# Two-stage splitting of the sweep-2 weights into words, with the prefetch and left-sum schedule of the first two sweep-2 trips

A Trainium2 kernel in Tile, reviewed for correctness before it was run.

## The reference

~~~python
import numpy as np
import jax
import jax.numpy as jnp
def _softmax(x, axis=-1):
    return jax.nn.softmax(x, axis=axis)
def _gelu(x):
    return jax.nn.gelu(x, approximate=True)
def _silu(x):
    return jax.nn.silu(x)
def _sigmoid(x):
    return jax.nn.sigmoid(x)
def _layernorm(x, axis=-1, eps=1e-5):
    m = jnp.mean(x, axis=axis, keepdims=True)
    v = jnp.var(x, axis=axis, keepdims=True)
    return (x - m) / jnp.sqrt(v + eps)
def _scatter_add(tgt, idx, src, axis=0):
    return tgt.at[idx].add(src)
def _segment_sum(src, seg, n):
    return jax.ops.segment_sum(src, seg, n)
kernel_name = 'mk_adj_preln_d1_adj_768_5037e4'
def setup_inputs(seed: int = 0):
    np.random.seed(seed)
    _w = jnp.asarray
    def _rec_inputs():
        import jax
        import jax.numpy as jnp
        _gk = jax.random.key(seed)
        x = -0.001003 + 1 * jax.random.normal(jax.random.fold_in(_gk, 1), (64, 256, 768), jnp.float32)
        _a = jax.random.bernoulli(jax.random.fold_in(_gk, 2), 0.015625, (64, 256, 256))
        adj = _a.astype(jnp.int32)
        return x, adj
    x, adj = _rec_inputs()
    def _L0_gnn_setup():
        import jax, jax.numpy as jnp
        import numpy as np
        B, L, H = (8, 256, 768)
        R = 128
        NUM_REL = 80
        NUM_BASE = NUM_REL // 2
        key = jax.random.key(seed)
        ks = jax.random.split(key, 12)
        s = 0.02
        E = jax.random.normal(ks[3], (NUM_REL, R), jnp.float32) * s
        E = E.at[0].set(0.0)
        return {'hidden_states': jax.random.normal(ks[0], (B, L, H), jnp.float32), 'heads': jax.random.randint(ks[1], (B, L, L), 0, 2), 'rels': jax.random.randint(ks[2], (B, L, L), 0, NUM_BASE), 'E': E, 'Wadj': jax.random.normal(ks[4], (H, H), jnp.float32) * s, 'badj': jnp.zeros((H,), jnp.float32), 'Wrev': jax.random.normal(ks[5], (H, H), jnp.float32) * s, 'brev': jnp.zeros((H,), jnp.float32), 'Wself': jax.random.normal(ks[6], (H, H), jnp.float32) * s, 'bself': jnp.zeros((H,), jnp.float32), 'Wr': jax.random.normal(ks[7], (H, R), jnp.float32) * s, 'br': jnp.zeros((H,), jnp.float32), 'Wrr': jax.random.normal(ks[8], (H, R), jnp.float32) * s, 'brr': jnp.zeros((H,), jnp.float32)}
    _L0_gnn_all = _L0_gnn_setup()
    _L0_gnn_in = {k: v for k, v in _L0_gnn_all.items() if k in ('E', 'Wadj', 'badj', 'Wrev', 'brev', 'Wself', 'bself', 'Wr', 'br', 'Wrr', 'brr', )}
    del _L0_gnn_all
    return {
        "x": x,
        "adj": adj,
        "L0_gnn_E": _L0_gnn_in["E"],
        "L0_gnn_Wadj": _L0_gnn_in["Wadj"],
        "L0_gnn_badj": _L0_gnn_in["badj"],
        "L0_gnn_Wrev": _L0_gnn_in["Wrev"],
        "L0_gnn_brev": _L0_gnn_in["brev"],
        "L0_gnn_Wself": _L0_gnn_in["Wself"],
        "L0_gnn_bself": _L0_gnn_in["bself"],
        "L0_gnn_Wr": _L0_gnn_in["Wr"],
        "L0_gnn_br": _L0_gnn_in["br"],
        "L0_gnn_Wrr": _L0_gnn_in["Wrr"],
        "L0_gnn_brr": _L0_gnn_in["brr"],
    }
def reference(x, adj, L0_gnn_E, L0_gnn_Wadj, L0_gnn_badj, L0_gnn_Wrev, L0_gnn_brev, L0_gnn_Wself, L0_gnn_bself, L0_gnn_Wr, L0_gnn_br, L0_gnn_Wrr, L0_gnn_brr):
    import jax
    import jax.numpy as jnp
    def _L0_gnn_ref(hidden_states, heads, rels, E, Wadj, badj, Wrev, brev, Wself, bself, Wr, br, Wrr, brr):
        import jax, jax.numpy as jnp
        import numpy as np
        B, L, H = (8, 256, 768)
        R = 128
        NUM_REL = 80
        NUM_BASE = NUM_REL // 2
        hs = hidden_states
        adj = heads.astype(hs.dtype)
        radj = jnp.swapaxes(adj, 1, 2)
        deg = adj.sum(-1)
        rdeg = radj.sum(-1)
        deg_c = jnp.where(deg > 0, deg, 1.0)
        rdeg_c = jnp.where(rdeg > 0, rdeg, 1.0)
        ctx = jnp.matmul(adj, hs @ Wadj.T + badj) / deg_c[..., None]
        ctx = ctx + jnp.matmul(radj, hs @ Wrev.T + brev) / rdeg_c[..., None]
        ctx = ctx + hs @ Wself.T + bself
        agg = jnp.einsum('bij,bijr->bir', adj, E[rels])
        rel = agg @ Wr.T + br * deg[..., None]
        rr = jnp.swapaxes(rels, 1, 2) + NUM_BASE
        rr = jnp.where(rr > NUM_BASE, rr, 0)
        ragg = jnp.einsum('bij,bijr->bir', radj, E[rr])
        rel = rel + ragg @ Wrr.T + brr * rdeg[..., None]
        return ctx + rel
    h = jnp.maximum(_layernorm(x, axis=-1), 0.0)
    x = x + _L0_gnn_ref(h, adj, adj, L0_gnn_E, L0_gnn_Wadj, L0_gnn_badj, L0_gnn_Wrev, L0_gnn_brev, L0_gnn_Wself, L0_gnn_bself, L0_gnn_Wr, L0_gnn_br, L0_gnn_Wrr, L0_gnn_brr)
    return x
~~~

## The kernel before

This version deadlocked:

~~~text
DeadlockException: Deadlock detected!
Tile w9_1_11231 (needed by I-11234, InstActivation from kernel.py::358) is waiting for a slot of tag 'w9' of pool 'pool1' (bufs=1); all of that tag's slots are held by w9_95.
Tile work7_11245 (needed by I-11246, InstTensorScalarPtr from kernel.py::351) is waiting for a slot of tag 'hilo' of pool 'pool1' (bufs=1); all of that tag's slots are held by work9_11227.
If the tiles on a line above must be live at the same time, raise bufs= for their tag or give some of them another tag.
  line 706, in kernel: with _tile.TileContext(nc) as tc:
~~~

~~~python
from contextlib import ExitStack
import concourse.bass as bass
import concourse.tile as tile
from concourse import mybir
from concourse.bass import ts
from concourse.masks import make_identity
from concourse._compat import with_exitstack
F32 = mybir.dt.float32
F32R = mybir.dt.float32r
BF16 = mybir.dt.bfloat16
I32 = mybir.dt.int32
AF = mybir.ActivationFunctionType
ALU = mybir.AluOpType
AX = mybir.AxisListType
P = 128
EPS = 1e-5
NMEAN, RSTD, RDEG, RRDEG = 8, 9, 10, 11
FIRST = -4096
STEP = 4096.0
PRODUCTS = {
    5: ("b0+b1", "+10"),
    7: ("a1+a2", "+22"),
    9: ("a0+a2", "+20"),
    15: ("b1+b2", "+11"),
    10: ("b2-a1", "+22 -11"),
    11: ("a1", "-12 +22 +10"),
    2: ("a2+b2", "+21 -01 -22"),
    3: ("a1+b1", "+12 -02 -11"),
    8: ("a1+b0+b1", "+02 -10"),
    6: ("a0+a2+b2", "+01 -20"),
    4: ("b2", "+21 -11 -20"),
    14: ("a0+a1+b0+b1", "-02"),
    12: ("a0+a2+b0+b2", "-01"),
    13: ("a0", "-00 +20 +02"),
    1: ("b0", "-00 +10 +01"),
}
LEFT1 = {
    "b0+b1": ("b0", ALU.add, "b1", "t0"),
    "b2-a1": ("b2", ALU.subtract, "a1", "t1"),
    "a1+b1": ("a1", ALU.add, "b1", "t2"),
    "a1+b0+b1": ("a1+b1", ALU.add, "b0", "b0"),
    "a0+a1+b0+b1": ("a0", ALU.add, "a1+b0+b1", "b1"),
    "a2+b2": ("a2", ALU.add, "b2", "a2"),
}
LEFT2 = {
    "a0+a2": ("a0", ALU.add, "a2", "a0"),
    "a1+a2": ("a1", ALU.add, "a2", "a1"),
    "a0+a2+b2": ("a0+a2", ALU.add, "b2", "a2"),
    "b1+b2": ("b1", ALU.add, "b2", "b1"),
    "a0+a2+b0+b2": ("b0", ALU.add, "a0+a2+b2", "a0+a2"),
}
ROWS = ((0, 1, None), (1, 2, None), (0, None, 2), (0, 2, 0), (1, None, 1), (1, 1, 0))
ORDER1 = (
    (5, "y", None, ((1, 1, 0),)),
    (10, "z", None, ((1, 1, 2),)),
    (8, "y", None, ((1, 1, 2),)),
    (11, "w", None, ((-1, 0, 2),)),
    (14, "y", 2, ((-1, 0, 2),)),
    (3, "w", 1, ((1, 1, 2),)),
    (13, "y", 3, ((-1, 0, 0),)),
    (2, "z", 0, ((1, 0, 1),)),
)
ORDER2 = (
    (7, "v", None, None),
    (9, "x", None, ((1, 0, 0),)),
    (15, "u", None, None),
    (7, "v", None, ((1, 0, 1, 2),)),
    (6, "x", None, ((1, 0, 1),)),
    (15, "u", None, ((1, 1, 1, 2),)),
    (4, "t", None, None),
    (12, "x", 4, ((-1, 1, 1),)),
    (4, "t", None, ((-1, 0, 1), (1, 1, 1))),
    (9, "x", None, None),
    (1, "x", 5, ((-1, 1, 0),)),
)
WORDS = {9: (5, 10), 7: (8, 11), 15: (14, 3), 4: (13, 2)}
LEFT_WORDS = (("x", "t0"), ("a", "a", "t1"), ("adj", "row", "t2"))
@with_exitstack
def kernel_body(
    ctx: ExitStack,
    tc: tile.TileContext,
    x: bass.AP,
    x_t: bass.AP,
    adj: bass.AP,
    e_t: bass.AP,
    wadj_t: bass.AP,
    wrev_t: bass.AP,
    wself_t: bass.AP,
    wr_t: bass.AP,
    wrr_t: bass.AP,
    bias: bass.AP,
    out: bass.AP,
):
    nc = tc.nc
    B, L, H = x.shape
    NREL = e_t.shape[1]
    NBASE = NREL // 2
    C = L // P
    F = H // P
    HO = H // 2
    NB = H // 3
    NROW = 5
    x_v = x.rearrange("b (c p) d -> b p c d", p=P)
    xt_v = x_t.rearrange("b (f p) i -> b p f i", p=P)
    adj_v = adj.rearrange("b (c p) s j -> b p c s j", p=P)
    out_v = out.rearrange("b (c p) d -> b p c d", p=P)
    const = ctx.enter_context(tc.tile_pool(name="const", bufs=1))
    ident = const.tile([P, P], F32, name="ident")
    make_identity(nc, ident)
    ones = const.tile([P, 1], F32, name="ones")
    nc.vector.memset(ones, 1.0)
    half = const.tile([P, C], F32, name="half")
    nc.vector.memset(half, -0.5)
    others = const.tile([P, B], F32, name="others")
    flag = const.tile([1, 1], I32, name="flag")
    def main_path(main: ExitStack):
        pool1 = main.enter_context(tc.tile_pool(name="pool1", bufs=1))
        pool2 = main.enter_context(tc.tile_pool(name="pool2", bufs=2))
        pool3 = main.enter_context(tc.tile_pool(name="pool3", bufs=3))
        dram = main.enter_context(tc.tile_pool(name="dram", bufs=3, space=bass.MemoryType.DRAM))
        kept = main.enter_context(tc.tile_pool(name="kept", bufs=1, space=bass.MemoryType.DRAM))
        ps3 = main.enter_context(tc.tile_pool(name="ps3", bufs=3, space=bass.MemoryType.PSUM))
        ps2 = main.enter_context(tc.tile_pool(name="ps2", bufs=2, space=bass.MemoryType.PSUM))
        ps1 = main.enter_context(tc.tile_pool(name="ps1", bufs=1, space=bass.MemoryType.PSUM))
        W = {n: pool1.tile([P, F, NB], F32, name=f"w{n}") for n in PRODUCTS}
        rows = pool1.tile([P, len(ROWS), NB], F32R, name="rows")
        hilo = pool1.tile([P, 2, C, H], F32R, tag="hilo", name="hilo")
        xT = pool1.tile([P, F, L], F32, tag="xT", name="xT")
        tok = [pool1.tile([P, C, NROW], F32, name=f"tok{i}") for i in range(2)]
        cols = [pool1.tile([P, C, 64], F32, name=f"cols{i}") for i in range(2)]
        def load_weights(products):
            for n in products:
                right = PRODUCTS[n][1]
                k, o = int(right[1]), int(right[2])
                v = (wadj_t, wrev_t, wself_t)[k].rearrange("(f p) o -> p f o", p=P)
                nc.sync.dma_start(W[n], v[:, :, ts(o, NB)])
        single = {right[1:]: n for n, (_, right) in PRODUCTS.items() if len(right) == 3}
        turned = set()
        def turn(n):
            if PRODUCTS[n][1][0] == "-" and n not in turned:
                nc.scalar.activation(W[n], W[n], AF.Copy, scale=-1.0)
                turned.add(n)
        def combine_weights(n, eng):
            first, *others = PRODUCTS[n][1].split()
            if not others:
                turn(n)
            for k, other in enumerate(others):
                m = single[other[1:]]
                turn(m)
                if other[0] == PRODUCTS[m][1][0]:
                    if first[0] == "-" and k == 0:
                        eng.tensor_tensor(W[n], W[m], W[n], op=ALU.subtract)
                    else:
                        eng.tensor_tensor(W[n], W[n], W[m], op=ALU.add)
                else:
                    assert first[0] == "+" or k > 0
                    eng.tensor_tensor(W[n], W[n], W[m], op=ALU.subtract)
        R = {}
        def load_rows():
            sizes = {"full": len(ROWS) * NB, "brow": H, "pick": 2 * P, "eT": NREL}
            work = pool2.tile([P, sum(sizes.values())], F32, tag="X", name="rows_work")
            wr = pool2.tile([P, 2, H], F32, tag="Xs", name="rows_wr")
            at = 0
            for n, size in sizes.items():
                R[n] = work[:, at : at + size]
                at += size
            for k in range(2):
                R[f"wr{k}"] = wr[:, k, :]
            nc.gpsimd.memset(work[:, : at - NREL], 0.0)
            R["full"] = R["full"].rearrange("p (k n) -> p k n", n=NB)
            R["pick"] = R["pick"].rearrange("p (k n) -> p k n", n=P)
            brow = R["brow"]
            nc.sync.dma_start(R["eT"], e_t)
            nc.sync.dma_start(R["wr0"], wr_t)
            nc.sync.dma_start(R["wr1"], wrr_t)
            for q in range(4):
                nc.sync.dma_start(brow[q * 32 : q * 32 + NROW, :], bias)
        def prepare_rows():
            eT, brow, pick = (R[n] for n in ("eT", "brow", "pick"))
            wr = R["wr0"], R["wr1"]
            for k, at in ((0, 1), (1, NBASE + 1)):
                to = pick[:, k, :].rearrange("p (q r) -> p q r", q=4)[:, :, 3 + k]
                nc.scalar.activation(to, eT[:, at : at + 1].to_broadcast([P, 4]), AF.Copy)
            for n in range(2):
                pr = ps2.tile([P, 512], F32, tag="pa", name=f"pr{n}")
                for k in range(2):
                    nc.tensor.matmul(pr[:, :HO], pick[:, k, :], wr[k][:, ts(n, HO)], start=(k == 0), stop=(k == 1))
                nc.vector.tensor_add(brow[:, ts(n, HO)], brow[:, ts(n, HO)], pr[:, :HO])
        def place_rows():
            brow, full = R["brow"], R["full"]
            hi = W[1].bitcast(F32R)
            for c in range(C):
                at = slice(c * 64, (c + 1) * 64)
                for k, (of, plus, minus) in enumerate(ROWS):
                    if of == c and minus is None:
                        nc.scalar.activation(full[at, k, :], brow[at, ts(plus, NB)], AF.Copy)
                    elif of == c and plus is None:
                        nc.scalar.activation(full[at, k, :], brow[at, ts(minus, NB)], AF.Copy, scale=-1.0)
                    elif of == c:
                        nc.gpsimd.tensor_tensor(
                            full[at, k, :], brow[at, ts(plus, NB)], brow[at, ts(minus, NB)], op=ALU.subtract
                        )
            nc.scalar.activation(hi, full, AF.Copy)
            nc.gpsimd.tensor_tensor(rows, full, hi.bitcast(F32), op=ALU.subtract)
            for q in (0, 2):
                at = slice(q * 32, (q + 1) * 32)
                nc.scalar.activation(rows[at], hi[at].bitcast(F32), AF.Copy)
        S = [{} for _ in range(B)]
        def load_x(b):
            s = S[b]
            s["x"] = pool1.tile([P, C, H], F32, tag="x", name=f"x_{b}")
            nc.sync.dma_start(s["x"], x_v[b])
        def load_adj(b):
            s = S[b]
            s["adj"] = pool1.tile([P, C, 2, L], I32, tag="adj", name=f"adj_{b}")
            nc.sync.dma_start(s["adj"], adj_v[b])
        def load_xt(b):
            s = S[b]
            nc.sync.dma_start(xT, xt_v[b])
        def load_sums(b, sweep):
            s = S[b]
            s["o"] = pool2.tile([P, C, H], F32, tag="o", name=f"o{sweep}_{b}")
            nc.sync.dma_start(s["o"], x_v[b] if sweep == 1 else s["sums"])
        def store_sums(b, c, sweep):
            s = S[b]
            if sweep == 1 and "sums" not in s:
                s["sums"] = kept.tile([P, C, H], F32, name=f"sums_{b}")
            to = s["sums"] if sweep == 1 else out_v[b]
            nc.sync.dma_start(to[:, c, :], s["o"][:, c, :])
        def degrees(b):
            s = S[b]
            t = tok[b % 2]
            s["a"] = pool2.tile([P, C, 2, L], F32R, tag="a", name=f"a_{b}")
            s["squares"] = pool2.tile([P, C], F32, tag="squares", name=f"squares_{b}")
            for c in range(C):
                for k in range(2):
                    nc.scalar.activation(s["a"][:, c, k, :], s["adj"][:, c, k, :], AF.Copy, accum_out=t[:, c, 4 - k : 5 - k])
                junk = pool1.tile([P, L], BF16, tag="junk", name=f"junk_{b}_{c}")
                nc.scalar.activation(junk, s["adj"][:, c, 1, :], AF.Square, accum_out=s["squares"][:, c : c + 1])
        def statistics(b):
            s = S[b]
            t, v = tok[b % 2], cols[b % 2]
            stats = pool2.tile([P, C, 2, 6], F32, tag="stats", name=f"stats_{b}")
            for c in range(C):
                for n in range(2):
                    nc.vector.bn_stats(stats[:, c, n, :], s["x"][:, c, ts(n, HO)])
                nc.vector.bn_aggr(v[:, c, NMEAN : RSTD + 1], stats[:, c, :, :])
            nc.vector.tensor_scalar(v[:, :, RSTD], v[:, :, RSTD], EPS, None, op0=ALU.add)
            nc.gpsimd.tensor_tensor(v[:, :, RSTD], v[:, :, RSTD], half, op=ALU.pow)
            nc.vector.tensor_scalar(v[:, :, NMEAN], v[:, :, NMEAN], -1.0, None, op0=ALU.mult)
            rest = pool2.tile([P, C], F32, tag="rest", name=f"rest_{b}")
            nc.vector.scalar_tensor_tensor(
                rest, s["squares"], 1.0, t[:, :, 3], op0=ALU.mult, op1=ALU.subtract, accum_out=others[:, b : b + 1]
            )
            nc.vector.tensor_scalar(t[:, :, 0:2], t[:, :, 3:5], 0.0, None, op0=ALU.is_gt)
            nc.vector.tensor_scalar(v[:, :, RDEG : RRDEG + 1], t[:, :, 3:5], 1.0, None, op0=ALU.max)
            nc.vector.reciprocal(v[:, :, RDEG : RRDEG + 1], v[:, :, RDEG : RRDEG + 1])
            to = v.rearrange("p c (k r) -> p c k r", k=2)[:, :, :, :NROW]
            nc.vector.tensor_copy(to, t.unsqueeze(2).to_broadcast([P, C, 2, NROW]))
        def spread(b):
            s = S[b]
            v = cols[b % 2]
            pt = ps1.tile([P, P], F32, tag="pt", name=f"pt_{b}")
            nc.tensor.transpose(pt, v.rearrange("p c k -> p (c k)"), ident)
            line = pool2.tile([P, P], F32, tag="line", name=f"line_{b}")
            nc.scalar.activation(line, pt, AF.Copy)
            s["tokT"] = pool3.tile([P, P], F32R, tag="tokT", name=f"tokT_{b}")
            nc.scalar.activation(s["tokT"], line, AF.Copy)
            d = dram.tile([4, C, P], F32, tag="d", name=f"d_{b}")
            for c in range(C):
                nc.sync.dma_start(d[:, c, :], line[c * 64 + NMEAN : c * 64 + RRDEG + 1, :])
            s["row"] = pool1.tile([P, 4, L], F32, tag="row", name=f"row_{b}")
            nc.sync.dma_start(
                s["row"].rearrange("p k i -> p (k i)"), d.rearrange("k c p -> (k c p)").partition_broadcast(P)
            )
            s["line"] = kept.tile([P, P], F32, name=f"kept_line_{b}")
            nc.sync.dma_start(s["line"], line)
        def normalise(b, c, last):
            s = S[b]
            v = cols[b % 2]
            rstd = v[:, c, RSTD : RSTD + 1]
            hx, hi, lo = (v[:, c, :] for v in (s["x"], hilo[:, 0], hilo[:, 1]))
            if last:
                nc.vector.scalar_tensor_tensor(lo, hx, rstd, hi.bitcast(F32), op0=ALU.mult, op1=ALU.subtract)
            else:
                nc.scalar.activation(hx, hx, AF.Relu, bias=v[:, c, NMEAN : NMEAN + 1])
                nc.scalar.activation(hi, hx, AF.Copy, scale=rstd)
        def new_left(b, sweep):
            s = S[b]
            third = sweep == 2 and b % 3 == 0 and b > 0
            s["X"] = (pool1 if third else pool2).tile(
                [P, F, 2, L], F32, tag="hilo" if third else "X", name=f"X{sweep}_{b}"
            )
            s["Xs"] = (pool1 if third else pool2).tile([P, F, L], F32, tag="xT" if third else "Xs", name=f"Xs{sweep}_{b}")
            s["L"] = {f"{'ab'[c]}{k}": s["X"][:, :, k, ts(c, P)] for c in range(C) for k in range(2)}
            s["L"] |= {f"{'ab'[c]}2": s["Xs"][:, :, ts(c, P)] for c in range(C)}
        def store_left(b):
            s = S[b]
            for n, many in (("X", 2), ("Xs", 1)):
                s["kept_" + n] = kept.tile([P, F, many, L], F32, name=f"kept_{n}_{b}")
                nc.scalar.dma_start(s["kept_" + n], s[n] if many > 1 else s[n].unsqueeze(2))
        def self_features(b):
            s = S[b]
            row = s["row"]
            parts = ((nc.gpsimd, 0, F),) if b > 0 else ((nc.gpsimd, 0, F // 2), (nc.vector, F // 2, F))
            for eng, f0, f1 in parts:
                for k, op in ((0, ALU.add), (1, ALU.mult)):
                    v = xT[:, f0:f1, :]
                    eng.tensor_tensor(v, v, row[:, k : k + 1, :].to_broadcast([P, f1 - f0, L]), op=op)
            nc.scalar.activation(s["Xs"], xT, AF.Relu)
        def aggregate(b, f):
            s = S[b]
            pa = ps2.tile([P, 512], F32, tag="pa", name=f"pa_{b}_{f}")
            k = 0
            for c in range(C):
                for part in range(2):
                    nc.tensor.matmul(
                        pa, hilo[:, part, c, ts(f, P)], s["a"][:, c, :, :].rearrange("p s i -> p (s i)"),
                        start=(k == 0), stop=(k == 2 * C - 1),
                    )
                    k += 1
            nc.vector.tensor_mul(
                s["X"][:, f, :, :].rearrange("p s i -> p (s i)"), pa, s["row"][:, 2:4, :].rearrange("p s i -> p (s i)")
            )
        def combine_left(b, name, eng=None):
            L = S[b]["L"]
            x, op, y, home = {**LEFT1, **LEFT2}[name]
            if home in L:
                L[name] = L[home]
            else:
                L[name] = pool1.tile([P, F, P], F32, tag=home, name=f"{name}_{b}")
            (eng or nc.gpsimd).tensor_tensor(L[name], L[x], L[y], op=op)
        left_words, right_words = {}, {}
        def split_left(b, n):
            value = S[b]["L"][PRODUCTS[n][0]]
            words = []
            for tag in LEFT_WORDS[len(left_words) % 3]:
                many = 2 if tag == "x" else 1
                pool = pool2 if tag == "a" else pool1
                t = pool.tile([P, many, F, P], F32R, tag=tag, name=f"words{len(words)}_{n}_{b}")
                words += [t[:, k] for k in range(many)]
            top = pool2.tile([P, F, P], F32, tag="top", name=f"top{n}_{b}")
            nc.vector.tensor_scalar(top.bitcast(I32), value.bitcast(I32), FIRST, None, op0=ALU.bitwise_and)
            nc.scalar.activation(words[0], top, AF.Copy)
            nc.vector.tensor_tensor(words[1], value, top, op=ALU.subtract)
            nc.vector.scalar_tensor_tensor(words[2], words[1].bitcast(F32), -STEP, top, op0=ALU.mult, op1=ALU.add)
            left_words[b, n] = words
        def split_right(n, eng):
            work = pool1.tile([P, 2, F, NB], F32, tag="hilo", name=f"work{n}")
            top, rest = work[:, 0], work[:, 1]
            nc.vector.tensor_scalar(top.bitcast(I32), W[n].bitcast(I32), FIRST, None, op0=ALU.bitwise_and)
            eng.tensor_tensor(rest, W[n], top, op=ALU.subtract)
            first, others, diff = (
                pool1.tile([P, F, NB], F32R, tag=f"w{m}", name=f"w{n}_{k}")
                for k, m in enumerate((WORDS[n][0], n, WORDS[n][1]))
            )
            nc.scalar.activation(first, top, AF.Copy)
            nc.scalar.activation(others, rest, AF.Copy, scale=STEP)
            nc.vector.scalar_tensor_tensor(diff, top, -1.0 / STEP, rest, op0=ALU.mult, op1=ALU.add)
            right_words[n] = first, others, diff
        def product_first(b, n, ps):
            l, r = left_words[b, n], right_words[n]
            for k in range(2):
                for f in range(F):
                    nc.tensor.matmul(
                        ps, l[k][:, f, :], r[k][:, f, :], start=(k == 0 and f == 0), stop=(k == 1 and f == F - 1)
                    )
            nc.scalar.activation(ps, ps, AF.Copy, scale=1.0 + 1.0 / STEP)
        def product(b, n, ps, start, row=None):
            words = (b, n) in left_words
            if words:
                l, r, start = left_words[b, n][2], right_words[n][2], False
            else:
                l, r = S[b]["L"][PRODUCTS[n][0]], W[n]
            for f in range(F):
                nc.tensor.matmul(
                    ps, l[:, f, :], r[:, f, :], start=(start and f == 0), stop=(row is None and f == F - 1),
                    skip_group_check=not start,
                )
            if row is not None:
                nc.tensor.matmul(ps, S[b]["tokT"], rows[:, row, :], start=False, stop=True, skip_group_check=not start)
        def add_out(b, ps, sign, c, n, many=1):
            o = S[b]["o"][:, c, n * NB : (n + many) * NB]
            if many > 1:
                o = o.rearrange("p (k n) -> p k n", k=many)
                ps = ps.unsqueeze(1).to_broadcast([P, many, NB])
            if sign > 0:
                nc.vector.tensor_add(o, o, ps)
            else:
                nc.vector.tensor_sub(o, o, ps)
        def multiply(b, n, bank, row, reads, sweep):
            banks = S[b].setdefault(f"banks{sweep}", {})
            if reads is None and (b, n) not in left_words:
                return
            start = bank not in banks
            if start:
                pool, tag = (ps1, "xy"[b % 2] if bank == "x" else bank) if bank in ("x", "y") else (ps3, "q")
                banks[bank] = pool.tile([P, 512], F32, tag=tag, name=f"{bank}{sweep}_{b}")[:, :NB]
            if reads is None:
                product_first(b, n, banks[bank])
                return
            product(b, n, banks[bank], start, row)
            for read in reads:
                add_out(b, banks[bank], *read)
        def flag_others():
            total = pool1.tile([P, 1], F32, name="total")
            nc.vector.tensor_reduce(total, others, AX.X, ALU.add)
            pf = ps1.tile([P, P], F32, tag="pt", name="pf")
            nc.tensor.matmul(pf[:1, :1], total, ones[:, :1], start=True, stop=True)
            nc.vector.tensor_scalar(flag, pf[:1, :1], 1.0, None, op0=ALU.min)
        def start():
            load_x(0)
            load_adj(0)
            load_xt(0)
            load_weights((5,))
            degrees(0)
            statistics(0)
            spread(0)
            load_rows()
            load_weights((10, 15, 8))
            load_adj(1)
            load_sums(0, 1)
            for c in range(C):
                normalise(0, c, False)
                normalise(0, c, True)
            load_x(1)
            load_weights((7, 11, 14, 3, 13, 9, 2, 12))
            new_left(0, 1)
            self_features(0)
            for f in range(F):
                aggregate(0, f)
            prepare_rows()
            load_xt(1)
            store_left(0)
            degrees(1)
            load_adj(2)
            combine_left(0, "b0+b1")
            combine_left(0, "b2-a1", nc.vector)
            combine_left(0, "a1+b1")
            combine_left(0, "a1+b0+b1")
            combine_weights(10, nc.vector)
        def first_step(k):
            if k == 0:
                turn(14)
            if k < len(ORDER1) - 2 and ORDER1[k + 2][0] != 14:
                combine_weights(ORDER1[k + 2][0], nc.vector)
            if k == 1:
                statistics(1)
            if k == 2:
                place_rows()
                spread(1)
            if k == 3:
                for c in range(C):
                    normalise(1, c, False)
                    normalise(1, c, True)
                load_x(2)
        def others_of_step(M, A, N, k):
            if A is not None:
                if k == 0:
                    new_left(A, 1)
                    self_features(A)
                for f in ((0, 1), (2, 3), (4,), (5,))[k] if 0 <= k < 4 else ():
                    aggregate(A, f)
                if k == 3:
                    store_left(A)
            if N is not None:
                if k == 0:
                    degrees(N)
                if k == 1:
                    statistics(N)
                    load_xt(N)
                if k == 2 and N + 1 < B:
                    load_adj(N + 1)
                if k == 3:
                    spread(N)
                if k == 4:
                    for c in range(C):
                        normalise(N, c, False)
                if k in (5, 6):
                    normalise(N, k - 5, True)
                if k == 6 and N + 1 < B:
                    load_x(N + 1)
        def step1(t):
            M, A, N = t, t + 1, t + 2
            A, N = (b if b < B else None for b in (A, N))
            wait = {0: 4, 1: 2}.get(t, 0)
            if A is not None:
                load_sums(A, 1)
            for k, product_of in enumerate(ORDER1):
                if t == 0:
                    first_step(k)
                if k == 2:
                    combine_left(M, "a0+a1+b0+b1")
                if k == 3:
                    combine_left(M, "a2+b2")
                multiply(M, *product_of, 1)
                for at in range(k, k + 1 if k + 1 < len(ORDER1) else k + 1 + wait):
                    others_of_step(M, A, N, at - wait)
                if t == B - 1 and k == 2:
                    flag_others()
                    load_sums(0, 2)
                    front2(0)
                if k == 5:
                    store_sums(M, 1, 1)
            if t == 1:
                for n in (12, 6, 4, 1):
                    combine_weights(n, nc.vector)
            if A is not None:
                for name in ("b0+b1", "b2-a1", "a1+b1", "a1+b0+b1"):
                    combine_left(A, name)
            store_sums(M, 0, 1)
        def front2(b):
            s = S[b]
            new_left(b, 2)
            nc.scalar.dma_start(s["X"], s["kept_X"])
            nc.scalar.dma_start(s["Xs"], s["kept_Xs"][:, :, 0, :])
            line = pool2.tile([P, P], F32, tag="line", name=f"line2_{b}")
            nc.sync.dma_start(line, s["line"])
            s["line2"] = line
        def step2(t):
            M, A = t, t + 1
            s = S[M]
            if A < B:
                load_sums(A, 2)
            if M > 0 and M + 2 < B:
                front2(M + 2)
            if M == 0:
                front2(1)
            s["tokT"] = pool3.tile([P, P], F32R, tag="tokT", name=f"tokT2_{M}")
            nc.scalar.activation(s["tokT"], s["line2"], AF.Copy)
            for k, (n, *how) in enumerate(ORDER2):
                b = A if (n, how[-1]) == (9, None) else M
                if k == (2 if M == 0 else 0):
                    combine_left(M, "a0+a2+b0+b2")
                if k == (5 if M == 0 else 0) and A < B:
                    ahead2(A)
                if b < B:
                    multiply(b, n, *how, 2)
                if M == 0 and n in WORDS and how[-1] is not None:
                    split_right(n, nc.gpsimd if k < 5 else nc.vector)
                if k == 1 and M > 1:
                    split_left(M, 4)
                if 1 < A < B and k in (3, 5, 8):
                    split_left(A, {3: 9, 5: 7, 8: 15}[k])
                if how[-1] and n == 4:
                    store_sums(M, 0, 2)
            store_sums(M, 1, 2)
            if M == 0 and B > 2:
                front2(2)
        def ahead2(b):
            for name in ("a0+a2", "a1+a2", "a0+a2+b2", "b1+b2"):
                combine_left(b, name)
        nc.scalar.activation(half[:, :1], half[:, :1], AF.Copy)
        for i in range(2):
            nc.vector.memset(tok[i], 1.0)
            nc.vector.memset(cols[i], 0.0)
        start()
        for t in range(B):
            step1(t)
            if t == 0:
                load_weights((6, 4, 1))
        ahead2(0)
        for t in range(B):
            step2(t)
    def general_path(sub: ExitStack):
        pool1 = sub.enter_context(tc.tile_pool(name="g1", bufs=1))
        psum = sub.enter_context(tc.tile_pool(name="gp", bufs=2, space=bass.MemoryType.PSUM))
        w_sb = [pool1.tile([P, F, H], F32, name=f"g_w{i}") for i in range(3)]
        for t, src in zip(w_sb, (wadj_t, wrev_t, wself_t)):
            nc.sync.dma_start(t, src.rearrange("(f p) o -> p f o", p=P))
        brow = pool1.tile([NROW, H], F32, name="g_brow")
        nc.sync.dma_start(brow, bias)
        eT = pool1.tile([P, NREL], F32, name="g_eT")
        nc.sync.dma_start(eT, e_t)
        wide = pool1.tile([P, P], F32, name="g_ones")
        nc.vector.memset(wide, 1.0)
        ew = pool1.tile([NREL, 2, H], F32, name="g_ew")
        for s, src in enumerate((wr_t, wrr_t)):
            w = pool1.tile([P, H], F32, name=f"g_wr{s}")
            nc.sync.dma_start(w, src)
            for n in range(2):
                pe = psum.tile([P, 512], F32, tag="po", name=f"g_pe{s}{n}")
                nc.tensor.matmul(pe[:NREL, :HO], eT, w[:, ts(n, HO)], start=True, stop=True)
                nc.vector.tensor_copy(ew[:, s, ts(n, HO)], pe[:NREL, :HO])
        with tc.For_i(0, B, 1) as b:
            x_sb = pool1.tile([P, C, H], F32, name="g_x")
            nc.sync.dma_start(x_sb, x_v[b])
            adj_sb = pool1.tile([P, C, 2, L], I32, name="g_adj")
            nc.sync.dma_start(adj_sb, adj_v[b])
            val = pool1.tile([P, C, 2, L], F32, name="g_val")
            nc.vector.tensor_copy(val, adj_sb)
            stats = pool1.tile([P, C, 2, 6], F32, name="g_stats")
            mv = pool1.tile([P, C, 2], F32, name="g_mv")
            h = pool1.tile([P, C, H], F32, name="g_h")
            for c in range(C):
                for n in range(2):
                    nc.vector.bn_stats(stats[:, c, n, :], x_sb[:, c, ts(n, HO)])
                nc.vector.bn_aggr(mv[:, c, :], stats[:, c, :, :])
            nc.vector.tensor_scalar(mv[:, :, 1], mv[:, :, 1], EPS, None, op0=ALU.add)
            nc.gpsimd.tensor_tensor(mv[:, :, 1], mv[:, :, 1], half, op=ALU.pow)
            for c in range(C):
                nc.vector.tensor_scalar(
                    h[:, c, :], x_sb[:, c, :], mv[:, c, 0:1], 0.0, op0=ALU.subtract, op1=ALU.max
                )
                nc.vector.tensor_scalar(h[:, c, :], h[:, c, :], mv[:, c, 1:2], None, op0=ALU.mult)
            tok = pool1.tile([P, C, NROW], F32, name="g_tok")
            nc.vector.memset(tok, 1.0)
            for k in range(2):
                nc.vector.tensor_reduce(tok[:, :, 4 - k], val[:, :, k, :], AX.X, ALU.add)
            nc.vector.tensor_scalar(tok[:, :, 0:2], tok[:, :, 3:5], 0.0, None, op0=ALU.is_gt)
            nc.vector.scalar_tensor_tensor(
                tok[:, :, 0:2], tok[:, :, 3:5], 0.0, tok[:, :, 0:2], op0=ALU.min, op1=ALU.add
            )
            tokT = pool1.tile([NROW, L], F32, name="g_tokT")
            for c in range(C):
                pt = psum.tile([P, 512], F32, tag="pt", name=f"g_pt{c}")
                nc.tensor.transpose(pt[:NROW, :P], tok[:, c, :], ident)
                nc.vector.tensor_copy(tokT[:, ts(c, P)], pt[:NROW, :P])
            pd = psum.tile([P, 512], F32, tag="pt", name="g_pd")
            for c in range(C):
                nc.tensor.matmul(
                    pd, wide, val[:, c].rearrange("p s i -> p (s i)"), start=(c == 0), stop=(c == C - 1)
                )
            rdeg = pool1.tile([P, 2 * L], F32, name="g_rdeg")
            nc.vector.tensor_scalar(rdeg, pd, 0.0, None, op0=ALU.is_le)
            nc.vector.scalar_tensor_tensor(rdeg, pd, 0.0, rdeg, op0=ALU.max, op1=ALU.add)
            nc.vector.reciprocal(rdeg, rdeg)
            left = pool1.tile([P, F, 3, L], F32, name="g_left")
            for f in range(F):
                pa = psum.tile([P, 512], F32, tag="pt", name=f"g_pa{f}")
                for c in range(C):
                    nc.tensor.matmul(
                        pa, h[:, c, ts(f, P)], val[:, c].rearrange("p s i -> p (s i)"),
                        start=(c == 0), stop=(c == C - 1),
                    )
                nc.vector.tensor_mul(left[:, f, 0:2, :].rearrange("p s i -> p (s i)"), pa, rdeg)
                ph = psum.tile([P, 512], F32, tag="po", name=f"g_ph{f}")
                for c in range(C):
                    nc.tensor.transpose(ph[:, ts(c, P)], h[:, c, ts(f, P)], ident)
                nc.vector.tensor_copy(left[:, f, 2, :], ph[:, :L])
            junk = pool1.tile([P, L], F32, name="g_junk")
            idx = pool1.tile([P, C, 2, L], F32, name="g_idx")
            for c in range(C):
                fwd, ifwd = val[:, c, 1, :], idx[:, c, 1, :]
                rev, irev = val[:, c, 0, :], idx[:, c, 0, :]
                nc.vector.tensor_scalar(ifwd, fwd, 0.0, float(NREL), op0=ALU.is_lt, op1=ALU.mult)
                nc.vector.tensor_add(ifwd, ifwd, fwd)
                nc.vector.tensor_scalar(ifwd, ifwd, 0.0, float(NREL - 1), op0=ALU.max, op1=ALU.min)
                nc.vector.tensor_scalar(irev, rev, float(NBASE), float(NREL - 1), op0=ALU.add, op1=ALU.min)
                nc.vector.scalar_tensor_tensor(irev, rev, 0.0, irev, op0=ALU.is_gt, op1=ALU.mult)
            sums = pool1.tile([P, NREL], F32, name="g_sums")
            sumsT = pool1.tile([NREL, 2, L], F32, name="g_sumsT")
            for s in range(2):
                for c in range(C):
                    for k in range(NREL):
                        nc.vector.scalar_tensor_tensor(
                            junk, idx[:, c, 1 - s, :], float(k), val[:, c, 1 - s, :], op0=ALU.is_equal, op1=ALU.mult,
                            accum_out=sums[:, k : k + 1],
                        )
                    ps = psum.tile([P, 512], F32, tag="pt", name=f"g_ps{s}{c}")
                    nc.tensor.transpose(ps[:NREL, :P], sums, ident)
                    nc.vector.tensor_copy(sumsT[:, s, ts(c, P)], ps[:NREL, :P])
            for c in range(C):
                for n in range(2):
                    terms = [(tokT[:, ts(c, P)], brow)]
                    terms += [(sumsT[:, s, ts(c, P)], ew[:, s, :]) for s in range(2)]
                    terms += [(left[:, f, s, ts(c, P)], w_sb[s][:, f, :]) for f in range(F) for s in range(3)]
                    po = psum.tile([P, 512], F32, tag="po", name=f"g_po{c}{n}")
                    for k, (lhsT, w) in enumerate(terms):
                        nc.tensor.matmul(
                            po[:, :HO], lhsT, w[:, ts(n, HO)], start=(k == 0), stop=(k == len(terms) - 1)
                        )
                    o = x_sb[:, c, ts(n, HO)]
                    nc.vector.tensor_add(o, po[:, :HO], o)
            nc.sync.dma_start(out_v[b], x_sb)
    with ExitStack() as main:
        with tc.manual_schedule():
            main_path(main)
    any_other = nc.values_load(flag[0:1, 0:1])
    with tc.If(any_other > 0), ExitStack() as sub:
        general_path(sub)
_PRE = "L0_gnn_"
_TRANSPOSED = ("E", "Wadj", "Wrev", "Wself", "Wr", "Wrr")
_ROWS = ("badj", "brev", "bself", "br", "brr")
def kernel(**inputs):
    import numpy as _np
    import concourse.bacc as _bacc
    import concourse.tile as _tile
    from concourse import mybir as _mybir
    from concourse.bass_utils import run_bass_kernel_spmd as _run
    x, adj = _np.asarray(inputs["x"]), _np.asarray(inputs["adj"])
    given = {
        "x": x,
        "x_t": x.transpose(0, 2, 1),
        "adj": _np.stack([adj.transpose(0, 2, 1), adj], axis=2),
        **{n: _np.asarray(inputs[_PRE + n]).T for n in _TRANSPOSED},
        "bias": _np.stack([_np.asarray(inputs[_PRE + n]) for n in _ROWS]),
    }
    nc = _bacc.Bacc("TRN2", target_bir_lowering=False, num_devices=1)
    arrays, args = {}, []
    for name, a in given.items():
        a = _np.ascontiguousarray(a)
        arrays[f"in_{name}_dram"] = a
        args.append(nc.dram_tensor(f"in_{name}_dram", a.shape, _mybir.dt.from_np(a.dtype), kind="ExternalInput").ap())
    args.append(nc.dram_tensor("out_0_dram", x.shape, _mybir.dt.float32, kind="ExternalOutput").ap())
    with _tile.TileContext(nc) as tc:
        kernel_body(tc, *args)
    r = _run(nc, [arrays], core_ids=[0])
    return r.results[0]["out_0_dram"]
~~~

## The change

Sweep 2 multiplies batches 2 and up with three float32r word products in place of one fp32 product, so the weights 9, 7, 15 and 4 must be split into three words. Batches 0 and 1 still use the plain fp32 weights. The split therefore runs in two stages: trip 0 makes `first` and `diff` in the slots of weights that sweep 1 has finished with, and trip 1 makes the third word in the weight's own slot after its last plain use. Because the scratch tile shares tag `hilo` with the third `X` buffer, the load of batch 3 moves to the end of trip 1.

~~~diff
--- before.py
+++ after.py
@@ -344,33 +344,34 @@
             nc.scalar.activation(words[0], top, AF.Copy)
             nc.vector.tensor_tensor(words[1], value, top, op=ALU.subtract)
             nc.vector.scalar_tensor_tensor(words[2], words[1].bitcast(F32), -STEP, top, op0=ALU.mult, op1=ALU.add)
             left_words[b, n] = words
-        def split_right(n, eng):
-            work = pool1.tile([P, 2, F, NB], F32, tag="hilo", name=f"work{n}")
+        def split_right(n, k):
+            work = pool1.tile([P, 2, F, NB], F32, tag="hilo", name=f"work{n}_{k}")
             top, rest = work[:, 0], work[:, 1]
-            nc.vector.tensor_scalar(top.bitcast(I32), W[n].bitcast(I32), FIRST, None, op0=ALU.bitwise_and)
-            eng.tensor_tensor(rest, W[n], top, op=ALU.subtract)
-            first, others, diff = (
-                pool1.tile([P, F, NB], F32R, tag=f"w{m}", name=f"w{n}_{k}")
-                for k, m in enumerate((WORDS[n][0], n, WORDS[n][1]))
-            )
-            nc.scalar.activation(first, top, AF.Copy)
-            nc.scalar.activation(others, rest, AF.Copy, scale=STEP)
-            nc.vector.scalar_tensor_tensor(diff, top, -1.0 / STEP, rest, op0=ALU.mult, op1=ALU.add)
-            right_words[n] = first, others, diff
+            names = [(f"w{m}", f"w{n}_{i}") for i, m in enumerate((*WORDS[n], n))]
+            tiles = [pool1.tile([P, F, NB], F32R, tag=t, name=m) for t, m in (names[:2] if k == 0 else names[2:])]
+            right_words.setdefault(n, []).extend(tiles)
+            if k == 0:
+                nc.vector.tensor_scalar(top.bitcast(I32), W[n].bitcast(I32), FIRST, None, op0=ALU.bitwise_and)
+                nc.scalar.activation(tiles[0], top, AF.Copy)
+            nc.vector.tensor_tensor(rest, W[n], top if k == 0 else right_words[n][0].bitcast(F32), op=ALU.subtract)
+            if k == 0:
+                nc.vector.scalar_tensor_tensor(tiles[1], top, -1.0 / STEP, rest, op0=ALU.mult, op1=ALU.add)
+            else:
+                nc.scalar.activation(tiles[0], rest, AF.Copy, scale=STEP)
         def product_first(b, n, ps):
             l, r = left_words[b, n], right_words[n]
             for k in range(2):
                 for f in range(F):
                     nc.tensor.matmul(
-                        ps, l[k][:, f, :], r[k][:, f, :], start=(k == 0 and f == 0), stop=(k == 1 and f == F - 1)
+                        ps, l[k][:, f, :], r[2 * k][:, f, :], start=(k == 0 and f == 0), stop=(k == 1 and f == F - 1)
                     )
             nc.scalar.activation(ps, ps, AF.Copy, scale=1.0 + 1.0 / STEP)
         def product(b, n, ps, start, row=None):
             words = (b, n) in left_words
             if words:
-                l, r, start = left_words[b, n][2], right_words[n][2], False
+                l, r, start = left_words[b, n][2], right_words[n][1], False
             else:
                 l, r = S[b]["L"][PRODUCTS[n][0]], W[n]
             for f in range(F):
                 nc.tensor.matmul(
@@ -521,9 +522,9 @@
             M, A = t, t + 1
             s = S[M]
             if A < B:
                 load_sums(A, 2)
-            if M > 0 and M + 2 < B:
+            if M > 1 and M + 2 < B:
                 front2(M + 2)
             if M == 0:
                 front2(1)
             s["tokT"] = pool3.tile([P, P], F32R, tag="tokT", name=f"tokT2_{M}")
@@ -531,23 +532,23 @@
             for k, (n, *how) in enumerate(ORDER2):
                 b = A if (n, how[-1]) == (9, None) else M
                 if k == (2 if M == 0 else 0):
                     combine_left(M, "a0+a2+b0+b2")
-                if k == (5 if M == 0 else 0) and A < B:
+                if k == (3 if M == 0 else 0) and A < B:
                     ahead2(A)
                 if b < B:
                     multiply(b, n, *how, 2)
-                if M == 0 and n in WORDS and how[-1] is not None:
-                    split_right(n, nc.gpsimd if k < 5 else nc.vector)
+                if M < 2 and n in WORDS and how[-1] is not None:
+                    split_right(n, M)
                 if k == 1 and M > 1:
                     split_left(M, 4)
                 if 1 < A < B and k in (3, 5, 8):
                     split_left(A, {3: 9, 5: 7, 8: 15}[k])
                 if how[-1] and n == 4:
                     store_sums(M, 0, 2)
             store_sums(M, 1, 2)
-            if M == 0 and B > 2:
-                front2(2)
+            if M < 2 and M + 2 < B:
+                front2(M + 2)
         def ahead2(b):
             for name in ("a0+a2", "a1+a2", "a0+a2+b2", "b1+b2"):
                 combine_left(b, name)
         nc.scalar.activation(half[:, :1], half[:, :1], AF.Copy)
~~~

## The check

The check is the build for the chip, then a run in the instruction-level simulator with its race detector on. The run must end, and the outputs must be finite and agree with the reference within bounds. The ways it can end:

A. it passes
B. a data race: two accesses to the same memory (SBUF, PSUM or DRAM) that nothing orders, a PSUM bank conflict among them
C. a semaphore race: a wait that different increments can meet, or an increment or clear that is not ordered with a wait and can change what the wait sees
D. deadlock or hang: instructions wait on each other for ever, whether the build finds the cycle, the simulator stops, or the run times out
E. NaN or inf turns up in an output or on the way
F. wrong values: finite, but they differ from the reference by more than the check allows
G. a read of memory that was never written or still holds another tile's data, or an access out of bounds
H. the build refuses the kernel: no space, an operand or instruction that the hardware rules do not allow, or a check of the builder such as low-precision accumulation
I. the chip stops the program with an error

## The review, before the run

**Slots of the weight tags.**
- Stage 0 writes tags w5/w10, w8/w11, w14/w3 and w13/w2. Those products occur only in `ORDER1`, so the last readers are in `step1(63)`, before `step2(0)`.
- Stage 1 writes w9, w7, w15 and w4 with `nc.scalar.activation(tiles[0], rest, AF.Copy, scale=STEP)`.
- The last readers of the old `W[n]` are `product(1, n)` and the subtract just above. Both come earlier in program order.
- From batch 2 on, all four products are in `left_words`, so `W[n]` is not read again. The reported cycle is gone.

**Tag `hilo`, one slot.** Eight work tiles follow the sweep-1 tile, each read only inside its own `split_right`. `X2_3` follows at the end of trip 1, and `X2_6` in trip 4 after batch 3 is finished. All are in order.

**Tag `line`, two slots.** In trip M ≥ 2, `front2(M + 2)` loads a line before `nc.scalar.activation(s["tokT"], s["line2"], AF.Copy)` frees the line of batch M. The load waits on the sync queue and the reader is on ScalarE. Nothing ahead of that reader needs the load, so this is a wait but no cycle.

**Tags `X`, `Xs`, `o` and `tokT`.** With the loads of batches 2 and 3 at the ends of trips 0 and 1, each new tile takes the slot of a batch already finished.

**Left words.** The splits rotate over three sets: (b,9), (b,7), (b,15), (b,4), (b+1,9) and so on. Each split comes just after the product that consumed the word set three back: k=1, 3, 5, 8. This is safe.

**PSUM.** Tag `q` has three banks for v, u and t. Bank `x` alternates between tags x and y by batch parity. `product_first` opens the group with `start=True`, and ScalarE rescales without touching the written bits. The `diff` product then accumulates, which is valid.

**Word indices and algebra.** The list is [first, diff, others]. `r[2 * k]` gives first and others, and `[1]` gives diff. Writing t for top and r for rest, (atbt + 4096·ar·br)(1 + 1/4096) + (at − 4096ar)(br − bt/4096) equals the full product. Stage 1 recovers `rest` from `first`, which holds `top`.

**Left sums in place: the least trusted place.** `LEFT2` gives `"a0+a2+b0+b2": ("b0", ALU.add, "a0+a2+b2", "a0+a2")`. Its home is the memory of `a0+a2`, so this combine destroys the left operand of product 9. Three cases follow.
- **M = 0:** product 9 runs at k=1 and the combine at k=2. This is safe.
- **M ≥ 2:** `split_left(A, 9)` copied `a0+a2` into words during the previous trip. The combine at k=0 is harmless.
- **M = 1:** `if k == (2 if M == 0 else 0)` runs the combine at k=0. `split_left` requires `1 < A`, so (1, 9) was never split, and the early product at k=9 of trip 0 returns. `multiply(1, 9, ...)` at k=1 takes the plain branch `l, r = S[b]["L"][PRODUCTS[n][0]], W[n]`. That view now holds a0+a2+b0+b2.

Tile orders this read after the write, so it is no race; it is a deterministic wrong operand. Bank `x` of batch 1 gains an extra (b0+b2)·W20. The reads after products 9, 6, 12 and 1 carry it into four of the six output blocks of batch 1.

For size, the b2 part alone is about 0.02·√(768·0.5) ≈ 0.39 per element, against outputs of order 1. That is far beyond rounding.

**Remaining checks.** Stage 1 leaves `top` unwritten and does not read it. Tile sizes under the shared tags match: 12288 bytes for `hilo` and 6144 for the weights. Matmul operands pair F32R with F32R and F32 with F32. Moving `ahead2(1)` to k=3 touches only batch 1.

Chances: A 4%, B 2%, C 1%, D 7%, E 1%, F 81%, G 1%, H 2%, I 1%.

Forecast: F

## The result

The version gave wrong values.

~~~text
output 0 (64, 256, 768): relative error 4.910e-02 (under 2e-2 is asked for); farthest at (1, 172, 130): -1.9796473979949951 for 0.24865210056304932
~~~

## The repair

A later version passed the same check. Against the failing version:

~~~diff
--- before.py
+++ after.py
@@ -531,7 +531,7 @@
             nc.scalar.activation(s["tokT"], s["line2"], AF.Copy)
             for k, (n, *how) in enumerate(ORDER2):
                 b = A if (n, how[-1]) == (9, None) else M
-                if k == (2 if M == 0 else 0):
+                if k == (2 if M < 2 else 0):
                     combine_left(M, "a0+a2+b0+b2")
                 if k == (3 if M == 0 else 0) and A < B:
                     ahead2(A)
~~~

## Why

The fault is one condition in `step2`, which the change left as it stood:

`if k == (2 if M == 0 else 0):`
`combine_left(M, "a0+a2+b0+b2")`

This left sum has no memory of its own. Its entry `("b0", ALU.add, "a0+a2+b2", "a0+a2")` names `a0+a2` as its home, so `L[name] = L[home]` makes both names one view. The add overwrites `a0+a2`, the left operand of product 9.

Trip 1 of sweep 2 runs in this order:
1. In trip 0, at k = 3, `ahead2(1)` built `a0+a2` and `a0+a2+b2` for batch 1.
2. At k = 0 of trip 1 the combine writes a0+a2+b0+b2 over `a0+a2`.
3. At k = 1, `multiply(1, 9, ...)` runs. `(1, 9)` is not in `left_words`, because the call that would split it, `split_left(A, ...)`, stands under `1 < A < B`. So `product` takes `l, r = S[b]["L"][PRODUCTS[n][0]], W[n]` and reads the overwritten view.

Tile orders the matmul after the add, so the race detector has nothing to report. Bank `x` of batch 1 receives an extra (b0+b2)·W[9].

Later products accumulate in that bank without clearing it, so every read of it carries the extra term:
- product 9 into block (c=0, n=0)
- product 6 into (0, 1)
- product 12 into (1, 1)
- product 1 into (1, 0)

The farthest element, (1, 172, 130), is batch 1, token 172 (c = 1), column 130 (n = 0). That is the block read after product 1. The two printed values differ by about 2.23.

The size fits as well. Four of six blocks in one of 64 batches are 1/96 of the elements. If the measure is a root-mean-square ratio, 4.910e-02 times √96 gives about 0.48 of the output's size in the bad blocks. The estimate for (b0+b2)·W[9] is near 0.57 per element, against outputs near 1.15, or about 0.50.

The other trips escape. Trip 0 combines at k = 2, after its product 9. From batch 2 on, `split_left(A, 9)` copied `a0+a2` into words in the trip before, so overwriting it at k = 0 does no harm.

The repair changes `M == 0` to `M < 2`. Batch 1 now combines at k = 2, after product 9 has been issued and well before product 12 at k = 7 needs the sum. No later product of that batch reads `a0+a2`. This cures the fault, because the operand is right when it is read.

The repair touches no other line. The two-stage `split_right`, the reordered word list, the moved `front2` and the earlier `ahead2` therefore passed as written.

The condition already stood in the version that deadlocked. That version also never split (1, 9), but its build stopped before any values existed.

The evidence does not settle which measure the check uses, nor does it list errors outside the farthest element.

## On a chip

Yes, a chip would read the same wrong operand and give wrong values: the add and the matmul run in the order the code gives them, and the operand is simply the wrong one, with no error to raise. This rests on the code alone; no chip run is shown.

## The review in hindsight

The review was right in letter and cause. The deciding step was asking, trip by trip, whether product 9 still read `a0+a2` or a copy of it: "`split_left` requires `1 < A`, so (1, 9) was never split". With the home column of `LEFT2`, this singled out M = 1 as the one trip that combines at k = 0 and still uses the plain operand. The four blocks it named include the one that holds the farthest element.

One step was thin. "That is far beyond rounding" compares the error per element, but the wrong blocks are only 1/96 of the output. A root-mean-square measure over the whole output dilutes that: the reported 4.910e-02 is only about two and a half times the bound. Working out that fraction would have shown how close the margin could be.

## What to carry to other kernels

When a schedule has a warm-up phase, list every condition on the trip number and, where they end the warm-up at different trips, check that each difference is meant. Here `M < 2` and `1 < A` treated batch 1 as plain, while the `M == 0` in the combine's condition treated it as already split; the `M == 0` that places `ahead2` was right and stayed. For a sum built in place, find the last reader of the value it overwrites in each kind of trip. Automatic ordering keeps such a read free of races but does not make it read the right value. When a deadlock has just been removed, check the unchanged lines too, since the deadlocked version gave no values to test them.
